# A change to a kernel

A Trainium2 kernel in raw Bass. Each change is traced through the code before it is run; then its result is given, and at the end why.

## The inputs

From the reference program:

~~~python
kernel_name = 'mk_lm_tower_d1_tok_ids768_r4_fb9ed2'
~~~

The reference program's inputs, by name, type and shape:

~~~text
x: int32 [32, 128]
mask_BS_i1_0: int32 [32, 128]
fside_BSS_graph: float32 [32, 128, 128]
L0_tok_tok_emb: float32 [30522, 192]
L0_tok_seg_emb: float32 [2, 192]
L0_tok_pos_emb: float32 [128, 192]
L0_tok_dense_w: float32 [192, 192]
L0_tok_dense_b: float32 [192]
L0_tok_ln_gamma: float32 [192]
L0_tok_ln_beta: float32 [192]
L0_attn_Wq: float32 [192, 768]
L0_attn_bq: float32 [768]
L0_attn_Wk: float32 [192, 768]
L0_attn_bk: float32 [768]
L0_attn_Wv: float32 [192, 768]
L0_attn_bv: float32 [768]
L0_attn_Wo: float32 [768, 192]
L0_attn_bo: float32 [192]
L0_ffn_Wr: float32 [8, 192]
L0_ffn_Wi: float32 [8, 768, 192]
L0_ffn_bi: float32 [8, 768]
L0_ffn_Wo: float32 [8, 192, 768]
L0_ffn_bo: float32 [8, 192]
~~~

## The kernel

This version passes the check below. Parts that the changes do not touch are left out, as marked.

~~~python
import concourse.bass as bass
from concourse import mybir
from contextlib import ExitStack
f32 = mybir.dt.float32
f32r = mybir.dt.float32r
bf16 = mybir.dt.bfloat16
i32 = mybir.dt.int32
u32 = mybir.dt.uint32
ALU = mybir.AluOpType
ACT = mybir.ActivationFunctionType
AX = mybir.AxisListType
P = 128
B, S, D = 32, 128, 192
DC = D // 2
NH, HD = 12, 64
A = NH * HD
HALF = 32
BAND = 2 * HALF + 1
G = 4
NG = B // G
SLOT = HALF + S
PITCH = NH * SLOT
HEAD_PAIRS = ((0, 4), (4, 6))
NE, F = 8, 768
# ... lines 25 to 40 stand in the diff
        value = eng.to_reg(value)
        eng.wait_ge(passed, 1)
    if not isinstance(value, int) or value > 0:
        eng.wait_ge(sem, value)
def exists(m):
    return not isinstance(m, int) or 0 <= m < B
def wait_count(eng, sem, value):
# ... lines 48 to 54 stand in the diff
    with ctx:
        def sb(name, shape, dt=f32):
            return ctx.enter_context(nc.sbuf_tensor(name, shape, dt))
        def sem(name):
            return ctx.enter_context(nc.semaphore(name))
        w_split = {m: qkv_split[:, i] for i, m in enumerate("qkv")}
        taken = [0]
        def part(a, b):
            at = taken[0]
# ... lines 64 to 68 left out
        seg0_pos = sb("seg0_pos", [P, D])
# ... lines 70 to 74 left out
        before = sb("before", [P, P], bf16)
        ones_bf = sb("ones_bf", [P, P], bf16)
        expert_i = sb("expert_i", [P, NE], i32)
        tile_i = sb("tile_i", [P, TILES], i32)
        step_i = sb("step_i", [P, STEPS], i32)
        token_i = sb("token_i", [P, B], i32)
        token_no = sb("token_no", [P, B])
        minus_half = sb("minus_half", [P, 1])
# ... lines 83 to 89 stand in the diff
        graph = [sb(f"graph{k}", [P, S]) for k in range(G)]
        seg_part = [sb(f"seg_part{k}", [P, D]) for k in range(2)]
        seg_pos = [sb(f"seg_pos{k}", [P, D]) for k in range(2)]
        emb = [sb(f"emb{k}", [P, D]) for k in range(2)]
        aggT = sb("aggT", [DC + 1, 2, S])
# ... lines 95 to 107 left out
        x_cat = [sb(f"x_cat{k}", [P, 4, P]) for k in range(2)]
        h_res = sb("h_res", [P, B, D])
        xT = sb("xT", [P, 4, G * S], f32r)
        qT, kT = part(A // P, G * S), part(A // P, G * S)
        score = [part(NH, S) for k in range(2)]
        up_raw = part(1, F)[:, 0, :]
        prob = [part(NH, S) for k in range(3)]
# ... lines 115 to 121 stand in the diff
        band_max0 = [sb(f"band_max0_{k}", [P, NH]) for k in range(2)]
        e_zero = [sb(f"e_zero{k}", [P, NH]) for k in range(2)]
# ... lines 124 to 129 left out
        h2 = [sb(f"h2_{k}", [P, D]) for k in range(2)]
        stats2 = sb("stats2", [P, 6])
        mv2 = sb("mv2", [P, 2])
        ve2 = sb("ve2", [P, 1])
        rstd2 = sb("rstd2", [P, 1])
        row_a = [sb(f"row_a{k}", [P, ROW]) for k in range(2)]
        row_b = [sb(f"row_b{k}", [P, ROW]) for k in range(2)]
# ... lines 137 to 145 left out
        e_gap = sb("e_gap", [P, 1])
        one_e = sb("one_e", [P, 1])
# ... lines 148 to 166 left out
        ps_probT = [ctx.enter_context(nc.psum_tensor(f"ps_probT{i}", [P, 512], f32)) for i in range(2)]
        ps_o = ctx.enter_context(nc.psum_tensor("ps_o", [P, 1024], f32))
        ps_a = ctx.enter_context(nc.psum_tensor("ps_a", [P, 512], f32))
        ps_x = ctx.enter_context(nc.psum_tensor("ps_x", [P, 512], f32))
# ... lines 171 to 178 left out
        ps_x2T = ps_agg
# ... lines 180 to 185 left out
        w_in = {m: sem(f"w{m}_in") for m in "qkv"}
        pad_zero = sem("pad_zero")
        setup_pool = sem("setup_pool")
# ... lines 189 to 199 stand in the diff
        wv_lo = sem("wv_lo")
# ... lines 201 to 203 left out
        seg_done = sem("seg_done")
        emb_done = sem("emb_done")
# ... lines 206 to 216 left out
        x_lo = sem("x_lo")
# ... lines 218 to 221 left out
        v_mm = [sem("v_mm_low"), sem("v_mm_high")]
        v_ev = [sem("v_ev_low"), sem("v_ev_high")]
        score_mm = sem("score_mm")
        score_ev = sem("score_ev")
        shear_out = sem("shear_out")
# ... lines 227 to 232 left out
        probT_mm = sem("probT_mm")
        probT_ev = sem("probT_ev")
        probT2_ev = sem("probT2_ev")
        oT_mm = sem("oT_mm")
        oT_ev = sem("oT_ev")
        rowb_x = sem("rowb_x")
# ... lines 239 to 248 left out
        placed = sem("placed")
        rank_free = sem("rank_free")
        row_done = sem("row_done")
# ... lines 252 to 272 left out
        def _(sp):
# ... lines 274 to 289 left out
            for m, raw in (("q", qT), ("k", kT), ("v", v)):
                w, flat = dram["w" + m], raw[:].rearrange("p a b -> p (a b)")
                sp.dma_start(flat[:, 0:A], w[0:P]).then_inc(w_in[m], 16)
                sp.dma_start(flat[0:64, A:2 * A], w[P:D]).then_inc(w_in[m], 16)
                sp.dma_start(flat[64:P, A:2 * A], w[0:64]).then_inc(w_in[m], 16)
                sp.dma_start(flat[:, 2 * A:3 * A], w[64:D]).then_inc(w_in[m], 16)
                for p in (64, 96):
                    sp.dma_start(bias_row[m][p:p + 1, :], dram["b" + m].rearrange("(o n) -> o n", o=1)).then_inc(w_in[m], 16)
            sp.dma_start(w_router[:], dram["router"].rearrange("(c p) e -> p c e", p=DC)).then_inc(const_in, 16)
            sp.dma_start(w_o[:], dram["wo"].rearrange("(c p) e -> p c e", p=P)).then_inc(const_in, 16)
            sp.wait_ge(setup_pool, CONSTANTS)
            sp.dma_start(shear[0:P * PITCH].rearrange("(n h m) -> n h m", h=NH, m=SLOT)[:, :, 0:HALF],
# ... lines 302 to 309 stand in the diff
                sp.dma_start(out[bass.ds(m * S, S), :], h2[k % 2][:]).then_inc(out_free[k % 2], 16)
            def shift(c, k):
                wait_apart(sp, setup_pool, score_ev, 2 * c + 2)
                sp.dma_start(shear[0:P * PITCH].rearrange("(n h m) -> n h m", h=NH, m=SLOT)[:, :, HALF:SLOT],
# ... lines 314 to 339 stand in the diff
            def load_up(e):
# ... lines 341 to 343 left out
                elif e == 2:
# ... lines 345 to 363 stand in the diff
                    for k in range(G):
                        wait_apart(sp, setup_pool, agg_mm, n + k + 1)
                        load_graph(n + 4 + k, k)
                for k in range(G):
# ... lines 368 to 375 left out
                        shift(c, k)
# ... lines 377 to 383 stand in the diff
            group(1)
            with sp.Fori(2, NG - 1) as g:
                group(g)
# ... lines 387 to 394 stand in the diff
        def _(pool):
            setup = [0]
            def made(ins):
                setup[0] += 1
                ins.then_inc(setup_pool, 1)
                pool.wait_ge(setup_pool, setup[0])
            made(pool.memset(ids[:, B:B + G], 0))
# ... lines 402 to 447 left out
            def stage_seg(g):
                wait_apart(pool, setup_pool, seg_done, 4 * g + 4)
                pool.tensor_copy(seg4[:], seg_f[:, bass.ds(4 * g + 4, G)]).then_inc(staged, 1)
                wait_apart(pool, setup_pool, staged, 2 * g + 4)
            def stage_ids(g):
                pool.tensor_copy(ids4[:], ids[:, bass.ds(4 * g + 8, G)]).then_inc(staged, 1)
                wait_apart(pool, setup_pool, staged, 2 * g + 5)
            def subtract_max(n, k):
                wait_apart(pool, setup_pool, max_done, 2 * n + 2)
                band = prob[k][:, :, 0:BAND]
# ... lines 458 to 472 stand in the diff
                                            row[k % 2][:], None).then_inc(free[k % 2], 16)
# ... lines 474 to 476 left out
            made(pool.memset(ident[:], 0.0))
            made(pool.affine_select(out=ident[:], in_=ident[:], compare_op=ALU.not_equal, fill=1.0, base=0,
                                    pattern=[[-1, P]], channel_multiplier=1))
            for k in range(2):
                made(pool.memset(x_cat[k][:, 3, :], 0.0))
                made(pool.memset(x_cat[k][:, 3, 64:65], 1.0))
                made(pool.memset(x_cat[k][:, 3, 96:97], 1.0))
            made(pool.iota(expert_i[:], pattern=[[1, NE]], base=0, channel_multiplier=0))
            made(pool.tensor_copy(expert_no[:], expert_i[:]))
            made(pool.iota(token_i[:], pattern=[[S, B]], base=0, channel_multiplier=1))
            made(pool.tensor_copy(token_no[:], token_i[:]))
            made(pool.tensor_scalar(route[:], expert_no[:], float(REGION), None, ALU.mult))
            made(pool.memset(ones_bf[:], 1.0))
            made(pool.memset(before[:], 1.0))
# ... lines 491 to 497 stand in the diff
                    embed(k, k)
# ... lines 499 to 512 left out
            for i, free in enumerate(rowa_free + rowb_free):
                pool.dma_start(rows[NOWHERE + i:NOWHERE + i + 1, 0:P], ident[0:1, :]).then_inc(free, 16)
            pool.iota(tile_i[:], pattern=[[1, TILES]], base=0, channel_multiplier=0).then_inc(later, 1)
            pool.iota(step_i[:], pattern=[[P, STEPS]], base=0, channel_multiplier=0).then_inc(later, 1)
            pool.memset(filler[:], 0.0).then_inc(later, 1)
            pool.wait_ge(later, 3)
# ... lines 519 to 525 stand in the diff
            pool.tensor_copy(ids4[:], ids[:, G:2 * G]).then_inc(staged, 1)
# ... lines 527 to 590 left out
        def _(act):
# ... lines 592 to 599 left out
            def x_t(a, k):
                act.wait_ge(xt_mm, a + 1)
                act.activation(xT[:, :, k * S:(k + 1) * S], ps_x[:].rearrange("p (c s) -> p c s", s=S),
                               ACT.Copy).then_inc(xt_ev, 1)
            def high(m, raw):
                act.wait_ge(w_in[m], 16 * 6)
                act.activation(w_split[m][:, 0:3, :].rearrange("p c n -> p (c n)"),
                               raw[:].rearrange("p a b -> p (a b)")[:, 0:3 * A], ACT.Copy).then_inc(w_hi, 1)
                act.wait_ge(setup_dve, 4)
                for p in (64, 96):
                    act.activation(w_split[m][p:p + 1, 4, :], bias_row[m][p:p + 1, :], ACT.Copy).then_inc(w_hi, 1)
# ... lines 611 to 632 left out
            def prob_t(n, k, u):
                act.wait_ge(probT_mm, 3 * n + u + 1)
                act.activation(probT[:, 4 * u:4 * u + 4, :], ps_probT[(3 * k + u) % 2][:].rearrange("p (h s) -> p h s", s=S),
                               ACT.Copy).then_inc(probT2_ev, 1)
            def fill(n, k):
                act.wait_ge(norm_done, 5 * n + 4)
# ... lines 639 to 649 stand in the diff
                act.activation(oT[:, c0:c1, :], ps_oT[:, c0:c1, :], ACT.Copy).then_inc(oT_ev, 1)
            def x2_t(n):
                act.wait_ge(x2T_mm, n + 1)
                act.activation(x2T[:], ps_x2T, ACT.Copy).then_inc(x2T_ev, 1)
            def exp_gap(n):
                act.wait_ge(choice, 8 * n + 8)
                act.activation(e_gap[:], gap[:], ACT.Exp).then_inc(e_gap_done, 1)
            act.wait_ge(setup_pool, EARLY)
# ... lines 658 to 733 left out
        def _(dve):
# ... lines 735 to 750 left out
            def x_parts(a, k):
# ... lines 752 to 754 left out
                cat = x_cat[k % 2][:].rearrange("p c s -> p (c s)")
# ... lines 756 to 791 left out
            def residual2(n, k):
# ... lines 793 to 795 left out
                dve.tensor_tensor(h2[k % 2][:], ps_attn, h_res[:, bass.ds(n, 1), :].rearrange("p o d -> p (o d)"),
                                  ALU.add).then_inc(h2_done, 1)
                dve.wait_ge(h2_done, 3 * n + 1)
                dve.bn_stats(stats2[:], h2[k % 2][:]).then_inc(h2_done, 1)
                wait_apart(dve, setup_pool, h2_done, 3 * n + 2)
                dve.bn_aggr(mv2[:], stats2[:]).then_inc(h2_done, 1)
# ... lines 802 to 808 stand in the diff
                dve.tensor_copy(logits[:], ps_logits).then_inc(choice, 1)
# ... lines 810 to 821 left out
            def place(n, k):
# ... lines 823 to 827 left out
                dve.tensor_tensor(pick1[:], where[:], is_1[:], ALU.mult).then_inc(placed, 1)
                dve.tensor_tensor(pick2[:], where[:], is_2[:], ALU.mult).then_inc(placed, 1)
                dve.wait_ge(placed, 9 * n + 3)
                dve.tensor_reduce(pos_f[:, 0:1], pick1[:], AX.X, ALU.add).then_inc(placed, 1)
                dve.tensor_reduce(pos_f[:, 1:2], pick2[:], AX.X, ALU.add).then_inc(placed, 1)
                dve.wait_ge(placed, 9 * n + 5)
                dve.wait_ge(rowb_free[k % 2], 8 * (n - k) + 16 * (k // 2) + 16)
                dve.tensor_copy(pos[k % 2][:], pos_f[:]).then_inc(placed, 1)
# ... lines 836 to 844 stand in the diff
            dve.memset(aggT[DC:DC + 1], 1.0).then_inc(setup_dve, 1)
# ... lines 846 to 945 left out
        def _(pe):
# ... lines 947 to 962 left out
            def turn_x(a, k, c=None):
                pe.wait_ge(x_lo, a + 1)
                wait_count(pe, xt_ev, a)
                if c is not None:
                    pe.wait_ge(v_ev[1], c + 1)
                    if exists(c - 4):
                        pe.wait_ge(choice, 8 * c - 31)
                for c in range(4):
                    mm = pe.transpose(ps_x[:, c * S:(c + 1) * S], x_cat[k % 2][:, c, :], ident[:])
                mm.then_inc(xt_mm, 1)
# ... lines 973 to 985 left out
            def values(n, k, half):
                for i, (cx, cw) in enumerate(TERMS):
                    mm = pe.matmul(ps_v[half][:, 0:A // 2], xT[:, cx, k * S:(k + 1) * S],
# ... lines 989 to 1001 left out
            def scores(g, k, u):
# ... lines 1003 to 1009 left out
                for i in range(i0, i1):
                    for o in range(2):
                        mm = pe.matmul(ps_score[:, o, i - i0, :], qT[64 * o:64 * o + 64, i, k * S:(k + 1) * S],
                                       kT[64 * o:64 * o + 64, i, k * S:(k + 1) * S], start=True, stop=True)
                mm.then_inc(score_mm, 1)
            def turn_prob(n, k, u):
# ... lines 1016 to 1023 left out
                for h in range(4 * u, 4 * u + 4):
                    mm = pe.transpose(ps_probT[i % 2][:, (h % 4) * S:(h % 4 + 1) * S], prob[k][:, h, :], ident[:])
                mm.then_inc(probT_mm, 1)
            def weigh(n, k, u):
                if u == 0:
                    pe.wait_ge(probT_ev, n + 1)
                else:
                    pe.wait_ge(probT2_ev, 2 * n + u)
                if u == 0:
                    pe.wait_ge(v_ev[0], n + 1)
                    pe.wait_ge(v_ev[1], n + 1)
                if u == 2:
                    wait_count(pe, h2_done, 3 * n - 2)
                for h in range(4 * u, 4 * u + 4):
                    r = 64 * (h % 2)
                    mm = pe.matmul(ps_oT[r:r + 64, h // 2, :], v[:, k, h * HD:(h + 1) * HD], probT[:, h, :],
                                   start=True, stop=True)
                if u:
                    mm.then_inc(oT_mm, 1)
            def output(n):
                pe.wait_ge(oT_ev, 2 * n + 2)
                for c in range(A // P):
                    mm = pe.matmul(ps_attn, oT[:, c, :], w_o[:, c, :], start=c == 0, stop=c == A // P - 1)
                mm.then_inc(attn_mm, 1)
            def turn_x2(n, k, mixed):
                pe.wait_ge(x2_done, n + 1)
                pe.wait_ge(h0_done, 3 * mixed - 2)
# ... lines 1051 to 1057 stand in the diff
                pe.wait_ge(xt_ev, turned)
# ... lines 1059 to 1061 left out
                for c in range(2):
                    mm = pe.matmul(ps_logits, x2T[:, c, :], w_router[:, c, :], start=c == 0, stop=c == 1)
                mm.then_inc(logit_mm, 1)
# ... lines 1065 to 1139 left out
            with pe.Fori(2, NG - 1) as g:
                group(g)
            group(NG - 1)
# ... lines 1143 to 1149 stand in the diff
        def sb(name, shape, dt=f32):
# ... lines 1151 to 1164 stand in the diff
        yw = [sb(f"yw{k}", [P, D]) for k in range(2)]
        token = [sb(f"token{k}", [P, 1], i32) for k in range(2)]
        ps_xT = ctx.enter_context(nc.psum_tensor("ps_xT", [P, 512], f32))
# ... lines 1168 to 1184 stand in the diff
        hT_ev = sem("hT_ev")
        y_mm = sem("y_mm")
# ... lines 1187 to 1391 stand in the diff
            return ctx.enter_context(nc.sbuf_tensor(name, shape, dt))
        shared = [sb("route", [P, NE]), sb("ident", [P, P]), sb("tile_row", [P, TILES]), sb("step", [P, STEPS]),
                  sb("filler", [P, ROW]), sb("row_of", [P, TILES], i32), sb("expert_of", [P, TILES], i32),
                  sb("end_of", [P, NE], i32)]
# ... lines 1396 to 1402 stand in the diff
           L0_tok_dense_b, L0_tok_ln_gamma, L0_tok_ln_beta, L0_attn_Wq, L0_attn_bq, L0_attn_Wk, L0_attn_bk,
# ... lines 1404 to 1412 left out
    arrays = {
# ... lines 1414 to 1418 left out
        "attn_bo": as_is(L0_attn_bo), "router": turned(L0_ffn_Wr, 1, 0), "wi": turned(L0_ffn_Wi, 0, 2, 1),
        "bi": as_is(L0_ffn_bi), "wout": turned(L0_ffn_Wo, 0, 2, 1), "bo": as_is(L0_ffn_bo),
    }
    nc = bacc.Bacc("TRN2", target_bir_lowering=False, num_devices=1)
    dram = {n: nc.dram_tensor(f"in_{n}", a.shape, mb.dt.from_np(a.dtype), kind="ExternalInput").ap()
# ... lines 1424 to 1430 stand in the diff
    return r.results[0]["out_rows"].reshape(B, S, D)
~~~

## The check

Each version is built for the chip and then run in the instruction-level simulator with its race detector on. The run must end, and the outputs must be finite and agree with the reference within bounds. A version can fail by a data race, a semaphore race, a deadlock, NaN or inf, wrong values, a read of memory that it has not written, or a refusal by the build. The simulator fills memory that was never written with NaN and refuses most reads of bytes that still belong to an earlier tile. The race detector takes semaphore waits and drains, with what follows from them, as order. Queue order serves between TensorE's matmuls and transposes, except in the row-tile case below; on another engine it does not order a compute instruction's write after an earlier compute instruction's read, whatever the distance. It also counts as data races, when nothing orders them, two engines on one PSUM bank and 32-partition quadrant, reads included; two matmuls from different row tiles of one tiling mode into one bank and quadrant; and two Pool instructions in which different Q7 cores both read or both write the same 16 partitions, the cores being counted from each operand's start partition. A wait on an engine's compute instruction covers its earlier compute instructions. Most reads of SBUF or PSUM bytes last written under another tensor's name are refused, padding included.

## Change 1, to the kernel above

~~~diff
--- before.py
+++ after.py
@@ -25,16 +25,18 @@
 FC = F // P
 T = B * S
 REGION = T + P
-LOAD_AT = (30, 31, 32, 33, 34, 35)
-EARLY_EXPERTS = len(LOAD_AT)
+LOAD_AT = (30, 31, 32, 33, 33, 34, 34, 35)
 ROW = D + 2
 NOWHERE = NE * REGION
 TILES = (2 * T + NE * (P - 1)) // P
 NO_TOKEN = 2 * T
 STEPS = T // P
-EARLY, CONSTANTS = 6, 24
+EARLY, CONSTANTS = 6, 23
 KC = 5
-ROOM = (NE - 3) * KC * F
+KU = 4
+PARTS = 2 + 5
+ROOM = 25 * F
+UP_TERMS = ((0, 0, P), (1, 1, P), (2, 0, P), (0, 2, P), (3, 3, 66))
 TERMS = ((0, 0), (1, 1), (2, 2), (0, 3), (3, 4))
 def wait_apart(eng, passed, sem, value):
     if not isinstance(value, int):
@@ -48,7 +50,7 @@
     if not isinstance(value, int) or value > 0:
         eng.wait_ge(sem, value)
 def attention_block(nc, dram, shared):
-    route, ident, tile_row, step, filler, row_of, expert_of, end_of, w_in_all, qkv_split, room = shared
+    route, ident, tile_row, step, filler, row_of, expert_of, end_of, w_in_all, weights_in, qkv_split, room = shared
     x_ids, mask, graphT = dram["ids"], dram["mask"], dram["graphT"]
     out, shear, rows = dram["out"], dram["shear"], dram["rows"]
     ctx = ExitStack()
@@ -83,7 +85,7 @@
         ids = sb("ids", [P, B + G], i32)
         seg_i = sb("seg_i", [P, B + G], i32)
         seg_f = sb("seg_f", [P, B + G])
-        up_hi = sb("up_hi", [DC + 1, F], f32r)
+        up_hi = sb("up_hi", [P, F], f32r)
         ids4 = sb("ids4", [P, G], i32)
         seg4 = sb("seg4", [P, G])
         tok = [sb(f"tok{k}", [P, D]) for k in range(G)]
@@ -115,7 +117,6 @@
         v = part(G, A)
         prob.append(part(NH, S))
         assert taken[0] == ROOM
-        zeros = prob[3][:].rearrange("p (o h) s -> p o (h s)", o=2)[:, 0, :]
         bias_row = {m: s_[:].rearrange("p (o h) s -> p o (h s)", o=2)[:, o, :]
                     for m, s_, o in (("q", score[0], 0), ("k", score[0], 1), ("v", score[1], 0))}
         band_max = sb("band_max", [P, NH])
@@ -189,11 +190,9 @@
         setup_dve = sem("setup_dve")
         later = sem("later")
         plan = sem("plan")
-        zeros_out = sem("zeros_out")
         raw_in = sem("raw_in")
         raw_hi_done = sem("raw_hi_done")
         raw_lo_done = sem("raw_lo_done")
-        w_in_done = sem("w_in_done")
         split_out = sem("split_out")
         w_hi = sem("w_hi")
         w_lo = sem("w_lo")
@@ -302,8 +301,6 @@
                          prob[0][:, :, 0:HALF]).then_inc(pad_zero, 16)
             sp.dma_start(shear[P * PITCH:P * PITCH + HALF].rearrange("(o m) -> o m", o=1),
                          prob[0][0:1, 0, 0:HALF]).then_inc(pad_zero, 16)
-            sp.dma_start(dram["w_up"][:, 4, 64:P, :].rearrange("e p f -> p e f"),
-                         zeros[0:64].unsqueeze(1).broadcast_to([64, NE, F])).then_inc(zeros_out, 16)
             sp.wait_ge(pad_zero, 32)
             def store_h2(m, k):
                 wait_apart(sp, setup_pool, h2_done, 3 * m + 1)
@@ -314,26 +311,25 @@
                              score[k % 2][:]).then_inc(shear_out, 16)
                 wait_apart(sp, setup_pool, shear_out, 16 * c + 16)
                 wait_apart(sp, setup_pool, probT_mm, 3 * c - 9)
-                if isinstance(c, int) and c == 3:
-                    sp.wait_ge(zeros_out, 16)
                 sp.dma_start(prob[k][:, :, 0:BAND],
                              bass.AP(shear.tensor, 0, [[PITCH + 1, P], [SLOT, NH], [1, BAND]])).then_inc(band_in, 16)
             def load_raw(e, c):
-                value = 176 * e + 64 * c
+                value = 16 * PARTS * e + 32 * c
                 if not isinstance(value, int) or value > 0:
                     wait_apart(sp, setup_pool, split_out, value)
-                sp.dma_start(up_raw[0:DC], dram["wi"][bass.ds(e, 1), c * DC:(c + 1) * DC, :].rearrange("o p f -> (o p) f")
+                rows_ = (P, 64)[c]
+                sp.dma_start(up_raw[0:rows_], dram["wi"][bass.ds(e, 1), c * P:c * P + rows_, :].rearrange("o p f -> (o p) f")
                              ).then_inc(raw_in, 16)
                 if c:
-                    sp.dma_start(up_raw[DC:DC + 1], dram["bi"][bass.ds(e, 1), :]).then_inc(raw_in, 16)
+                    sp.dma_start(up_raw[64:65], dram["bi"][bass.ds(e, 1), :]).then_inc(raw_in, 16)
             def store_split(e, c):
                 wait_apart(sp, setup_pool, raw_lo_done, 2 * e + c + 1)
                 hi, lo = up_hi, up_raw
                 if c == 0:
-                    parts = ((hi, 0, 96, 0, 0), (hi, 0, 64, 1, 64), (hi, 64, 96, 2, 0), (lo, 0, 96, 3, 0))
+                    parts = ((hi, 0, P, 0, 0), (lo, 0, P, 2, 0))
                 else:
-                    parts = ((hi, 0, 32, 0, 96), (hi, 32, 96, 1, 0), (hi, 0, 96, 2, 32), (lo, 0, 32, 3, 96),
-                             (lo, 32, 96, 4, 0), (hi, 96, 97, 4, 64), (lo, 96, 97, 4, 96))
+                    parts = ((hi, 0, 64, 1, 0), (hi, 0, 64, 1, 64), (lo, 0, 64, 3, 0), (hi, 64, 65, 3, 64),
+                             (lo, 64, 65, 3, 65))
                 for src, r0, r1, chunk, at in parts:
                     sp.dma_start(dram["w_up"][bass.ds(e, 1), chunk, at:at + r1 - r0, :].rearrange("o p f -> (o p) f"),
                                  src[r0:r1].bitcast(f32)).then_inc(split_out, 16)
@@ -345,19 +341,22 @@
                     for m in range(2):
                         sp.wait_ge(v_mm[m], B)
                 elif e < 5:
+                    sp.wait_ge(v_mm[0], B)
+                    sp.wait_ge(v_mm[1], B)
+                    sp.wait_ge(score_mm, 2 * B)
+                elif e == 5:
                     sp.wait_ge(score_mm, 2 * B)
                     sp.wait_ge(shear_out, 16 * B)
-                elif e == 5:
-                    sp.wait_ge(split_out, 176 * NE)
-                    sp.wait_ge(probT_mm, 3 * (B - 3))
                 elif e == 6:
-                    sp.wait_ge(probT_mm, 3 * (B - 1))
-                    sp.wait_ge(oT_mm, 2 * (B - 3))
+                    sp.wait_ge(shear_out, 16 * B)
+                    sp.wait_ge(split_out, 16 * PARTS * NE)
                 else:
-                    sp.wait_ge(probT_mm, 3 * B)
-                    sp.wait_ge(oT_mm, 2 * B)
-                sp.dma_start(w_in_all[:, e].bitcast(f32), dram["w_up"][e].rearrange("c p f -> p c f")
-                             ).then_inc(w_in_done, 16)
+                    sp.wait_ge(probT_mm, 3 * (B - 2))
+                if e == 0:
+                    sp.wait_ge(split_out, 16 * PARTS * (NE - 2))
+                sp.dma_start(w_in_all[:, e, 0:3].bitcast(f32), dram["w_up"][e, 0:3].rearrange("c p f -> p c f")
+                             ).then_inc(weights_in[e], 16)
+                sp.dma_start(w_in_all[0:66, e, 3].bitcast(f32), dram["w_up"][e, 3, 0:66]).then_inc(weights_in[e], 16)
             def group(g):
                 n = 4 * g
                 if exists(n + 4):
@@ -377,7 +376,7 @@
                     if exists(c) and k % 2 == 0:
                         load_raw(g, k // 2)
                     if isinstance(g, int):
-                        for e in range(EARLY_EXPERTS):
+                        for e in range(NE):
                             if LOAD_AT[e] == c:
                                 load_up(e)
             group(0)
@@ -387,8 +386,7 @@
             group(NG - 1)
             group(NG)
             group(NG + 1)
-            sp.wait_ge(split_out, 176 * NE)
-            sp.wait_ge(w_in_done, 16 * EARLY_EXPERTS)
+            sp.wait_ge(split_out, 16 * PARTS * NE)
             for k in range(2):
                 sp.wait_ge(out_free[k], 16 * (B // 2 + 1))
         @block.gpsimd
@@ -458,15 +456,16 @@
                 pool.tensor_tensor(band, band, all_heads(band_max0[k % 2]), ALU.subtract).then_inc(sub_done, 1)
             def low_raw(e, c):
                 wait_apart(pool, setup_pool, raw_hi_done, 2 * e + c + 1)
-                pool.tensor_tensor(up_raw[0:DC + c].bitcast(f32r), up_raw[0:DC + c], up_hi[0:DC + c].bitcast(f32),
+                n = (P, 65)[c]
+                pool.tensor_tensor(up_raw[0:n].bitcast(f32r), up_raw[0:n], up_hi[0:n].bitcast(f32),
                                    ALU.subtract).then_inc(raw_lo_done, 1)
             def rstd2_(n):
                 rstd(h2_done, 3 * n + 3, mv2, ve2, rstd2, 1e-5, h2_rstd, n)
             def scatter(n, k):
                 wait_apart(pool, setup_pool, placed, 9 * n + 9)
-                pool.tensor_copy(row_a[k % 2][:, D + 1:D + 2], token_no[:, bass.ds(n, 1)]).then_inc(row_done, 1)
+                pool.tensor_copy(row_a[k % 2][:, 1:2], token_no[:, bass.ds(n, 1)]).then_inc(row_done, 1)
                 wait_apart(pool, setup_pool, rowb_x, n + 1)
-                pool.tensor_copy(row_b[k % 2][:, D + 1:D + 2], token_no[:, bass.ds(n, 1)]).then_inc(row_done, 1)
+                pool.tensor_copy(row_b[k % 2][:, 1:2], token_no[:, bass.ds(n, 1)]).then_inc(row_done, 1)
                 wait_apart(pool, setup_pool, row_done, 2 * n + 2)
                 for row, free, c in ((row_a, rowa_free, 0), (row_b, rowb_free, 1)):
                     pool.indirect_dma_start(rows, bass.IndirectOffsetOnAxis(ap=pos[k % 2][:, c:c + 1], axis=0),
@@ -491,7 +490,6 @@
             made(pool.affine_select(out=before[:], in_=before[:], compare_op=ALU.is_ge, fill=0.0, base=-1,
                                     pattern=[[1, P]], channel_multiplier=-1))
             made(pool.memset(prob[0][:, :, 0:HALF], 0.0))
-            made(pool.memset(zeros, 0.0))
             assert setup[0] == CONSTANTS
             for k in range(G + 2):
                 if 2 <= k < G:
@@ -519,7 +517,7 @@
             pool.tensor_copy(tile_no[:], tile_i[:]).then_inc(later, 1)
             pool.tensor_scalar(base[:], expert_no[:], float(REGION), None, ALU.mult).then_inc(later, 1)
             pool.tensor_copy(step[:], step_i[:]).then_inc(later, 1)
-            pool.memset(filler[:, D + 1:D + 2], float(NO_TOKEN)).then_inc(later, 1)
+            pool.memset(filler[:, 1:2], float(NO_TOKEN)).then_inc(later, 1)
             pool.wait_ge(later, 4)
             pool.tensor_scalar(tile_row[:], tile_no[:], float(P), None, ALU.mult).then_inc(later, 1)
             pool.wait_ge(emb_done, 2 * G)
@@ -639,11 +637,12 @@
                 act.activation(prob[k][:, :, BAND:S], all_heads(p_zero, S - BAND), ACT.Copy).then_inc(fill_done, 1)
             def high_raw(e, c):
                 act.wait_ge(raw_in, 48 * e + (16, 48)[c])
-                act.activation(up_hi[0:DC + c], up_raw[0:DC + c], ACT.Copy).then_inc(raw_hi_done, 1)
+                n = (P, 65)[c]
+                act.activation(up_hi[0:n], up_raw[0:n], ACT.Copy).then_inc(raw_hi_done, 1)
             def copy_row(n, k):
                 act.wait_ge(x2_done, n + 1)
                 act.wait_ge(rowb_free[k % 2], 8 * (n - k) + 16 * (k // 2) + 16)
-                act.activation(row_b[k % 2][:, 0:D], row_a[k % 2][:, 0:D], ACT.Copy).then_inc(rowb_x, 1)
+                act.activation(row_b[k % 2][:, 2:ROW], row_a[k % 2][:, 2:ROW], ACT.Copy).then_inc(rowb_x, 1)
             def o_t(n, half):
                 act.wait_ge(oT_mm, 2 * n + half + 1)
                 c0, c1 = ((0, 4), (4, 6))[half]
@@ -802,7 +801,7 @@
             def norm2(n, k):
                 dve.wait_ge(h2_rstd, 2 * n + 2)
                 dve.wait_ge(rowa_free[k % 2], 8 * (n - k) + 16 * (k // 2) + 16)
-                dve.tensor_scalar(row_a[k % 2][:, 0:D], h2[k % 2][:], mv2[:, 0:1], rstd2[:, 0:1],
+                dve.tensor_scalar(row_a[k % 2][:, 2:ROW], h2[k % 2][:], mv2[:, 0:1], rstd2[:, 0:1],
                                   ALU.subtract, ALU.mult).then_inc(x2_done, 1)
             def choose(n):
                 dve.wait_ge(logit_mm, n + 1)
@@ -836,9 +835,9 @@
                 dve.wait_ge(e_gap_done, n + 1)
                 dve.tensor_scalar(one_e[:], e_gap[:], 1.0, None, ALU.add).then_inc(placed, 1)
                 dve.wait_ge(placed, 9 * n + 7)
-                dve.reciprocal(row_a[k % 2][:, D:D + 1], one_e[:]).then_inc(placed, 1)
+                dve.reciprocal(row_a[k % 2][:, 0:1], one_e[:]).then_inc(placed, 1)
                 dve.wait_ge(placed, 9 * n + 8)
-                dve.tensor_tensor(row_b[k % 2][:, D:D + 1], row_a[k % 2][:, D:D + 1], e_gap[:], ALU.mult).then_inc(placed, 1)
+                dve.tensor_tensor(row_b[k % 2][:, 0:1], row_a[k % 2][:, 0:1], e_gap[:], ALU.mult).then_inc(placed, 1)
             dve.sem_inc(rank_free, 1)
             for s_ in out_free:
                 dve.sem_inc(s_, 16)
@@ -1051,7 +1050,7 @@
                 if exists(n + 4):
                     pe.wait_ge(v_ev[0], n + 5)
                 for c in range(2):
-                    mm = pe.transpose(ps_x2T[:, c, :], row_a[k % 2][:, c * DC:(c + 1) * DC], ident[:])
+                    mm = pe.transpose(ps_x2T[:, c, :], row_a[k % 2][:, 2 + c * DC:2 + (c + 1) * DC], ident[:])
                 mm.then_inc(x2T_mm, 1)
             def router(n, turned):
                 pe.wait_ge(x2T_ev, n + 1)
@@ -1143,7 +1142,7 @@
             group(NG)
             group(NG + 1)
 def expert_block(nc, dram, shared):
-    route, ident, tile_row, step, filler, row_of, expert_of, end_of, w_in_all = shared[:9]
+    route, ident, tile_row, step, filler, row_of, expert_of, end_of, w_in, weights_in = shared[:10]
     out, rows = dram["out"], dram["rows"]
     ctx = ExitStack()
     with ctx:
@@ -1151,14 +1150,13 @@
             return ctx.enter_context(nc.sbuf_tensor("ffn_" + name, shape, dt))
         def sem(name):
             return ctx.enter_context(nc.semaphore("ffn_" + name))
-        w_in = w_in_all
         w_out = sb("w_out", [P, NE, FC, D])
         out_b = sb("out_b", [P, NE, D])
         RING = 4
-        x = [sb(f"x{k}", [P, ROW]) for k in range(RING)]
-        tail = [sb(f"tail{k}", [P, ROW - D]) for k in range(RING)]
-        x_cat = [sb(f"x_cat{k}", [P, 4, P]) for k in range(2)]
-        xT = [sb(f"xT{k}", [P, 4, P], f32r) for k in range(2)]
+        AHEAD = 2
+        x = [sb(f"x{k}", [P, ROW + 64]) for k in range(RING)]
+        tail = [sb(f"tail{k}", [P, 2]) for k in range(RING)]
+        xT = [sb(f"xT{k}", [P, 4, P], f32r) for k in range(RING)]
         h = [sb(f"h{k}", [P, F]) for k in range(2)]
         hT = sb("hT", [P, FC, P])
         y = [sb(f"y{k}", [P, D]) for k in range(2)]
@@ -1168,17 +1166,16 @@
         ps_h = [ctx.enter_context(nc.psum_tensor(f"ps_h{k}", [P, 1024], f32)) for k in range(2)]
         ps_hT = ctx.enter_context(nc.psum_tensor("ps_hT", [P, 1024], f32))
         ps_y = ctx.enter_context(nc.psum_tensor("ps_y", [P, 512], f32))
-        weights_in = [sem(f"weights_in{e}") for e in range(NE)]
+        ps_xA, ps_xB = ps_xT[:, 0:P], ps_xT[:, P:2 * P]
         w_ready = sem("w_ready")
         b_ready = sem("b_ready")
+        ones_made = sem("ones_made")
+        filled = sem("filled")
+        x_in = [sem(f"x_in{k}") for k in range(RING)]
+        tail_done = sem("tail_done")
+        xT_mm = sem("xT_mm")
         x_hi = sem("x_hi")
         x_lo = sem("x_lo")
-        started = sem("started")
-        made_d = sem("made_d")
-        filled = sem("filled")
-        x_in = [sem(f"x_in{k}") for k in range(RING)]
-        xT_mm = sem("xT_mm")
-        xT_ev = sem("xT_ev")
         h_mm = sem("h_mm")
         gelu_done = sem("gelu_done")
         hT_mm = sem("hT_mm")
@@ -1187,205 +1184,182 @@
         y_done = sem("y_done")
         added = sem("added")
         block = ctx.enter_context(nc.Block())
-        def load_out(e):
-            nc.sync.dma_start(w_out[:, e], dram["wout"][e].rearrange("(c p) n -> p c n", p=P)).then_inc(weights_in[e], 16)
-        def load_in(e):
-            nc.sync.dma_start(w_in[:, e].bitcast(f32), dram["w_up"][e].rearrange("c p f -> p c f")
-                              ).then_inc(weights_in[e], 16)
         def fill_rows(eng, experts):
             for e in experts:
                 at = eng.value_load(end_of[0:1, e:e + 1], min_val=0, max_val=NE * REGION - P)
                 eng.dma_start(rows[bass.ds(at, P), :], filler[:]).then_inc(filled, 16)
         @block.sync
         def _(sp):
-            sp.sem_inc(started, 1)
+            def load_out(e):
+                sp.dma_start(w_out[:, e], dram["wout"][e].rearrange("(c p) n -> p c n", p=P)).then_inc(weights_in[e], 16)
+            def ready(e):
+                sp.wait_ge(weights_in[e], 48)
+                sp.sem_inc(w_ready, 1)
+            def load_x(t):
+                k = t % RING
+                if t >= RING:
+                    sp.wait_ge(xT_mm, t - RING + 1)
+                    sp.wait_ge(tail_done, t - RING + 1)
+                at = sp.value_load(row_of[0:1, t:t + 1], min_val=0, max_val=NOWHERE)
+                sp.dma_start(x[k][:, 0:ROW], rows[bass.ds(at, P), :]).then_inc(x_in[k], 16)
+                sp.dma_start(x[k][:, ROW:ROW + 64], rows[bass.ds(at, P), ROW - 64:ROW]).then_inc(x_in[k], 16)
             fill_rows(sp, range(0, NE, 2))
             load_out(0)
             sp.wait_ge(filled, 16 * (NE + 1))
-            def ready(e):
-                sp.wait_ge(weights_in[e], 16 if e < EARLY_EXPERTS else 32)
-                sp.sem_inc(w_ready, 1)
-            def load(t, k):
-                at = sp.value_load(row_of[0:1, bass.ds(t, 1)], min_val=0, max_val=NOWHERE)
-                sp.dma_start(x[k][:], rows[bass.ds(at, P), :]).then_inc(x_in[k], 16)
-            for k in range(RING):
-                load(k, k)
+            for t in range(RING):
+                load_x(t)
             load_out(1)
             sp.dma_start(out_b[:], bass.AP(dram["bo"].tensor, 0, [[0, P], [D, NE], [1, D]])).then_inc(b_ready, 16)
+            for e in range(2, NE):
+                load_out(e)
             ready(0)
-            for t in range(3):
-                sp.wait_ge(x_lo, 2 * t + 2)
-                load(t + RING, t)
-                load_out(t + 2)
-            for e in range(5, NE):
-                load_out(e)
-            for e in range(EARLY_EXPERTS, NE):
-                load_in(e)
+            for t in range(RING, RING + 2):
+                load_x(t)
             for e in range(1, NE):
                 ready(e)
-            sp.wait_ge(x_lo, 2 * 3 + 2)
-            load(3 + RING, 3)
-            with sp.Fori(1, TILES // RING - 1) as r:
-                for k in range(RING):
-                    t = RING * r + k
-                    wait_apart(sp, started, x_lo, 2 * t + 2)
-                    load(t + RING, k)
-            for t in range(TILES // RING * RING, TILES):
-                sp.wait_ge(x_lo, 2 * (t - RING) + 2)
-                load(t, t % RING)
+            for t in range(RING + 2, TILES):
+                load_x(t)
         @block.gpsimd
         def _(pool):
-            def add(t, k):
-                wait_apart(pool, started, y_done, 3 * t + 3)
+            def add(t):
+                k = t % 2
+                pool.wait_ge(y_done, 3 * t + 3)
                 pool.indirect_dma_start(out, bass.IndirectOffsetOnAxis(ap=token[k][:], axis=0), yw[k][:], None,
                                         bounds_check=T - 1, oob_is_err=False, compute_op=ALU.add).then_inc(added, 16)
-                wait_apart(pool, started, added, 16 * t + 16)
-            with pool.Fori(0, TILES // 2) as r:
-                for k in range(2):
-                    add(2 * r + k, k)
-            add(TILES - 1, (TILES - 1) % 2)
+                pool.wait_ge(added, 16 * t + 16)
+            for t in range(TILES):
+                add(t)
         @block.scalar
         def _(act):
             fill_rows(act, range(1, NE, 2))
             act.dma_start(rows[NOWHERE:NOWHERE + P, :], filler[:]).then_inc(filled, 16)
-            def split(t, k, kx):
-                act.wait_ge(x_in[kx], 16 * (t // RING) + 16 if isinstance(t, int) else 4 * (t - kx) + 16)
-                wait_count(act, xT_mm, t - 1)
-                cat = x_cat[k][:].rearrange("p c s -> p (c s)")
-                act.activation(cat[:, 0:D].bitcast(f32r), x[kx][:, 0:D], ACT.Copy).then_inc(x_hi, 1)
-                act.activation(cat[:, 2 * D:2 * D + 64].bitcast(f32r), x[kx][:, P:D], ACT.Copy).then_inc(x_hi, 1)
-            def x_t(t, k):
+            def high(t):
+                k = t % RING
                 act.wait_ge(xT_mm, t + 1)
-                act.activation(xT[k][:], ps_xT[:].rearrange("p (c s) -> p c s", s=P), ACT.Copy).then_inc(xT_ev, 1)
-            def gelu(t, k):
+                if t >= RING:
+                    act.wait_ge(h_mm, t - RING + 1)
+                act.activation(xT[k][:, 0:2, :], ps_xT[:, 0:2 * P].rearrange("p (c s) -> p c s", s=P),
+                               ACT.Copy).then_inc(x_hi, 1)
+                act.activation(xT[k][0:64, 3, :], ps_xB[0:64], ACT.Copy).then_inc(x_hi, 1)
+            def gelu(t):
                 act.wait_ge(h_mm, t + 1)
-                act.activation(h[k][:], ps_h[k][:, 0:F], ACT.Gelu).then_inc(gelu_done, 1)
-            act.wait_ge(made_d, 4)
-            split(0, 0, 0)
-            split(1, 1, 1)
-            x_t(0, 0)
-            x_t(1, 1)
-            split(2, 0, 2)
-            gelu(0, 0)
-            def turn(t, k, kx):
-                gelu(t, k)
-                x_t(t + 1, 1 - k)
-                split(t + 2, k, kx)
-            with act.Fori(0, (TILES - 3) // 4) as r:
-                for k in range(4):
-                    turn(4 * r + 1 + k, (k + 1) % 2, (k + 3) % 4)
-            for t in range((TILES - 3) // 4 * 4 + 1, TILES - 2):
-                turn(t, t % 2, (t + 2) % 4)
-            gelu(TILES - 2, (TILES - 2) % 2)
-            x_t(TILES - 1, (TILES - 1) % 2)
-            gelu(TILES - 1, (TILES - 1) % 2)
+                if t >= 2:
+                    act.wait_ge(hT_mm, 2 * t - 2)
+                act.activation(h[t % 2][:], ps_h[t % 2][:, 0:F], ACT.Gelu).then_inc(gelu_done, 1)
+            for t in range(AHEAD):
+                high(t)
+            for t in range(TILES):
+                if t + AHEAD < TILES:
+                    high(t + AHEAD)
+                gelu(t)
         @block.vector
         def _(dve):
-            for k in range(2):
-                dve.memset(x_cat[k][:, 3, 64:P], 0.0).then_inc(made_d, 1)
-                dve.wait_ge(made_d, 2 * k + 1)
-                dve.memset(x_cat[k][:, 3, 64:P:32], 1.0).then_inc(made_d, 1)
-            def low(t, k, kx):
+            for k in range(RING):
+                dve.memset(xT[k][64:66, 3, :].bitcast(f32), 1.0).then_inc(ones_made, 1)
+            def keep_tail(t):
+                k = t % RING
+                dve.wait_ge(x_in[k], 32 * (t // RING) + 32)
+                if t >= RING:
+                    dve.wait_ge(y_done, 3 * (t - RING) + 3)
+                dve.tensor_copy(tail[k][:], x[k][:, 0:2]).then_inc(tail_done, 1)
+            def low(t):
+                k = t % RING
                 dve.wait_ge(x_hi, 2 * t + 2)
-                cat = x_cat[k][:].rearrange("p c s -> p (c s)")
-                dve.tensor_tensor(cat[:, D:2 * D], x[kx][:, 0:D], cat[:, 0:D], ALU.subtract).then_inc(x_lo, 1)
-                if not isinstance(t, int) or t >= RING:
-                    dve.wait_ge(y_done, 3 * t + 3 - 3 * RING)
-                dve.tensor_copy(tail[kx][:], x[kx][:, D:ROW]).then_inc(x_lo, 1)
+                dve.tensor_tensor(xT[k][:, 2, :], ps_xA, xT[k][:, 0, :].bitcast(f32), ALU.subtract).then_inc(x_lo, 1)
+                dve.tensor_tensor(xT[k][64:P, 1, :], ps_xB[64:P], xT[k][64:P, 1, :].bitcast(f32),
+                                  ALU.subtract).then_inc(x_lo, 1)
             def h_t(t):
-                for half in range(2):
+                for half, (c0, c1) in enumerate(((0, 4), (4, 6))):
                     dve.wait_ge(hT_mm, 2 * t + half + 1)
-                    c0, c1 = ((0, 4), (4, 6))[half]
+                    if t:
+                        dve.wait_ge(y_mm, t)
                     dve.tensor_copy(hT[:, c0:c1, :], ps_hT[:, c0 * P:c1 * P].rearrange("p (c s) -> p c s", s=P)).then_inc(hT_ev, 1)
-            def add_bias(t, k):
-                e = dve.value_load(expert_of[0:1, bass.ds(t, 1)], min_val=0, max_val=NE - 1)
+            def add_bias(t):
+                k = t % 2
+                e = dve.value_load(expert_of[0:1, t:t + 1], min_val=0, max_val=NE - 1)
                 dve.wait_ge(y_mm, t + 1)
-                dve.tensor_tensor(y[k][:], ps_y[:, k * 256:k * 256 + D],
+                dve.tensor_tensor(y[k][:], ps_y[:, 0:D],
                                   out_b[:, bass.ds(e, 1), :].rearrange("p o n -> p (o n)"), ALU.add).then_inc(y_done, 1)
-            def weigh(t, k, kx):
+            def weigh(t):
+                k, kx = t % 2, t % RING
                 dve.wait_ge(y_done, 3 * t + 1)
-                if not isinstance(t, int) or t >= 2:
-                    dve.wait_ge(added, 16 * t - 16)
+                if t >= 2:
+                    dve.wait_ge(added, 16 * (t - 2) + 16)
                 dve.tensor_scalar(yw[k][:], y[k][:], tail[kx][:, 0:1], None, ALU.mult).then_inc(y_done, 1)
                 dve.tensor_copy(token[k][:], tail[kx][:, 1:2]).then_inc(y_done, 1)
-            def turn(t, k):
-                low(t + 2, k % 2, (k + 2) % 4)
-                add_bias(t - 1, (k - 1) % 2)
+            for t in range(AHEAD):
+                keep_tail(t)
+                low(t)
+            dve.wait_ge(b_ready, 16)
+            for t in range(TILES):
+                if t + AHEAD < TILES:
+                    keep_tail(t + AHEAD)
+                if t:
+                    add_bias(t - 1)
+                if t + AHEAD < TILES:
+                    low(t + AHEAD)
                 h_t(t)
-                weigh(t - 1, (k - 1) % 2, (k - 1) % 4)
-            low(0, 0, 0)
-            low(1, 1, 1)
-            dve.wait_ge(b_ready, 16)
-            low(2, 0, 2)
-            h_t(0)
-            for t in range(1, 4):
-                turn(t, t % 4)
-            with dve.Fori(1, (TILES - 2) // 4) as r:
-                for k in range(4):
-                    turn(4 * r + k, k)
-            for t in range((TILES - 2) // 4 * 4, TILES - 2):
-                turn(t, t % 4)
-            for t in range(TILES - 2, TILES):
-                add_bias(t - 1, (t - 1) % 2)
-                h_t(t)
-                weigh(t - 1, (t - 1) % 2, (t - 1) % 4)
-            add_bias(TILES - 1, (TILES - 1) % 2)
-            weigh(TILES - 1, (TILES - 1) % 2, (TILES - 1) % 4)
+                if t:
+                    weigh(t - 1)
+            add_bias(TILES - 1)
+            weigh(TILES - 1)
         @block.tensor
         def _(pe):
-            def turn_x(t, k):
-                pe.wait_ge(x_lo, 2 * t + 1)
-                wait_count(pe, xT_ev, t)
-                for c in range(4):
-                    mm = pe.transpose(ps_xT[:, c * P:(c + 1) * P], x_cat[k][:, c, :], ident[:])
-                mm.then_inc(xT_mm, 1)
+            def turn_x(t):
+                k = t % RING
+                pe.wait_ge(x_in[k], 32 * (t // RING) + 32)
+                if t:
+                    pe.wait_ge(x_lo, 2 * (t - 1) + 2)
+                pe.transpose(ps_xA, x[k][:, 2:2 + P], ident[:])
+                pe.transpose(ps_xB, x[k][:, 2 + P:2 + 2 * P], ident[:]).then_inc(xT_mm, 1)
             def expert(t):
-                return pe.value_load(expert_of[0:1, bass.ds(t, 1)], min_val=0, max_val=NE - 1)
-            def up(t, k, e):
+                return pe.value_load(expert_of[0:1, t:t + 1], min_val=0, max_val=NE - 1)
+            def up(t, e):
+                k = t % RING
                 pe.wait_ge(w_ready, e + 1)
-                pe.wait_ge(xT_ev, t + 1)
+                pe.wait_ge(x_lo, 2 * t + 2)
+                if t >= 2:
+                    pe.wait_ge(gelu_done, t - 1)
                 for c0, c1 in ((0, 512), (512, F)):
-                    for i, (cx, cw) in enumerate(TERMS):
-                        mm = pe.matmul(ps_h[k][:, c0:c1], xT[k][:, cx, :],
-                                       w_in[:, bass.ds(e, 1), cw, c0:c1].rearrange("p o f -> p (o f)"),
-                                       start=i == 0, stop=i == KC - 1)
+                    for i, (cx, cw, n) in enumerate(UP_TERMS):
+                        mm = pe.matmul(ps_h[t % 2][:, c0:c1], xT[k][0:n, cx, :],
+                                       w_in[0:n, bass.ds(e, 1), cw, c0:c1].rearrange("p o f -> p (o f)"),
+                                       start=i == 0, stop=i == len(UP_TERMS) - 1)
                 mm.then_inc(h_mm, 1)
-            def turn_h(t, k):
+            def turn_h(t):
                 for half, (c0, c1) in enumerate(((0, 4), (4, 6))):
                     if half == 0:
                         pe.wait_ge(gelu_done, t + 1)
+                    if t:
+                        pe.wait_ge(hT_ev, 2 * t - 1 + half)
                     for c in range(c0, c1):
-                        mm = pe.transpose(ps_hT[:, c * P:(c + 1) * P], h[k][:, c * P:(c + 1) * P], ident[:])
+                        mm = pe.transpose(ps_hT[:, c * P:(c + 1) * P], h[t % 2][:, c * P:(c + 1) * P], ident[:])
                     mm.then_inc(hT_mm, 1)
-            def down(t, k, e):
+            def down(t, e):
+                k = t % 2
+                if t:
+                    pe.wait_ge(y_done, 3 * (t - 1) + 1)
                 for c in range(FC):
                     if c in (0, 4):
                         pe.wait_ge(hT_ev, 2 * t + (1 if c == 0 else 2))
-                    mm = pe.matmul(ps_y[:, k * 256:k * 256 + D], hT[:, c, :],
+                    mm = pe.matmul(ps_y[:, 0:D], hT[:, c, :],
                                    w_out[:, bass.ds(e, 1), c, :].rearrange("p o n -> p (o n)"),
                                    start=c == 0, stop=c == FC - 1)
                 mm.then_inc(y_mm, 1)
-            turn_x(0, 0)
-            turn_x(1, 1)
-            up(0, 0, expert(0))
-            def turn(t, k):
-                turn_h(t - 1, k)
-                up(t, (k + 1) % 2, expert(t))
-                e = expert(t - 1)
-                turn_x(t + 1, k)
-                down(t - 1, k, e)
-            for t in (1, 2, 3, 4):
-                turn(t, (t - 1) % 2)
-            with pe.Fori(0, (TILES - 3 - 4) // 4) as r:
-                for k in range(4):
-                    turn(4 * r + 5 + k, k % 2)
-            for t in range(5 + (TILES - 3 - 4) // 4 * 4, TILES - 1):
-                turn(t, (t - 1) % 2)
-            turn_h(TILES - 2, (TILES - 2) % 2)
-            up(TILES - 1, (TILES - 1) % 2, expert(TILES - 1))
-            down(TILES - 2, (TILES - 2) % 2, expert(TILES - 2))
-            turn_h(TILES - 1, (TILES - 1) % 2)
-            down(TILES - 1, (TILES - 1) % 2, expert(TILES - 1))
+            pe.wait_ge(ones_made, RING)
+            for t in range(AHEAD):
+                turn_x(t)
+            for t in range(TILES):
+                if t:
+                    turn_h(t - 1)
+                up(t, expert(t))
+                e = expert(t - 1) if t else None
+                if t + AHEAD < TILES:
+                    turn_x(t + AHEAD)
+                if t:
+                    down(t - 1, e)
+            turn_h(TILES - 1)
+            down(TILES - 1, expert(TILES - 1))
 def tower(nc, dram):
     with ExitStack() as ctx:
         def sb(name, shape, dt=f32):
@@ -1396,7 +1370,8 @@
         with ExitStack() as first_user:
             qkv_split = first_user.enter_context(nc.sbuf_tensor("qkv_split", [P, 3, KC, A], f32r))
             room = first_user.enter_context(nc.sbuf_tensor("room", [P, ROOM], f32))
-        shared += [sb("w_in_all", [P, NE, KC, F], f32r), qkv_split, room]
+        weights_in = [ctx.enter_context(nc.semaphore(f"weights_in{e}")) for e in range(NE)]
+        shared += [sb("w_in_all", [P, NE + 2, KU, F], f32r), weights_in, qkv_split, room]
         attention_block(nc, dram, shared)
         expert_block(nc, dram, shared)
 def kernel(x, mask_BS_i1_0, fside_BSS_graph, L0_tok_tok_emb, L0_tok_seg_emb, L0_tok_pos_emb, L0_tok_dense_w,
@@ -1424,7 +1399,7 @@
             for n, a in arrays.items()}
     dram["out"] = nc.dram_tensor("out_rows", (T, D), f32, kind="ExternalOutput").ap()
     dram["shear"] = nc.dram_tensor("shear", (P * PITCH + HALF,), f32, kind="Internal").ap()
-    dram["w_up"] = nc.dram_tensor("w_up", (NE, KC, P, F), f32, kind="Internal").ap()
+    dram["w_up"] = nc.dram_tensor("w_up", (NE, KU, P, F), f32, kind="Internal").ap()
     dram["rows"] = nc.dram_tensor("rows", (NOWHERE + P, ROW), f32, kind="Internal").ap()
     tower(nc, dram)
     r = run_bass_kernel_spmd(nc, [{f"in_{n}": a for n, a in arrays.items()}], core_ids=[0])
~~~

### Trace

1. The hunks in order.
 - Constants: `LOAD_AT` has 8 entries, `CONSTANTS` is 23, `KU = 4`, `PARTS = 7`, `ROOM = 25 * F`, and `UP_TERMS` is new.
 - Attention: `up_hi` grows to 128 rows, and `zeros` with its DMA and memset is gone.
 - `load_raw`, `store_split`, `high_raw`, `low_raw` split 128 + 64 rows.
 - `load_up` loads all 8 experts and increments `weights_in[e]`.
 - The row layout becomes gate, token, x, so columns 0, 1 and 2:ROW.
 - Experts: loops are unrolled; x is transposed before the hi/lo split; `xT` is a ring of 4; `ps_y` has one slot.
 - Tower: `w_in_all` is `[P, NE + 2, KU, F]`, the semaphores move outside both blocks, and DRAM `w_up` has 4 chunks.

2. Is the overlay consistent? `w_in_all` is 10·4·F = 40F, and `qkv_split` (15F) plus `room` (25F) is 40F. In units of F: q 0-4, k 5-9, v weights 10-14, qT 15-18, kT 19-22, score0 23-24, score1 25-26, `up_raw` 27, prob0 28-29, prob1 30-31, prob2 32-33, v 34-37, prob3 38-39. The parts sum to 25F, so the assert holds. Expert e takes 4e to 4e+3, and the last 8F are never loaded or read.

3. Each overwrite against its last reader.
 - e0 and e1 cover q and k 5-7. Their own waits are in lines left out; the branch above `elif e == 2` is unchanged, and formerly e0 was exactly q and e1 exactly k.
 - e2 (8-11) is k and v weights: `v_mm` reaches B, after e1's wait on the same queue.
 - e3 (12-15) is v weights and qT: `v_mm` and `sp.wait_ge(score_mm, 2 * B)`.
 - e4 (16-19) is qT and kT: the same waits.
 - e5 (20-23) adds score0: `shear_out` 16·B.
 - e6 (24-27) is both scores and `up_raw`: `shear_out` 16·B and `split_out` 16·7·8 = 896.
 - e7 (28-31) is prob0 and prob1, last used by tokens 28 and 29. `turn_prob(29)` ends at 90, and the wait is 3·(B−2) = 90. This closes to the unit.

4. The split counts. `load_raw` waits 112e + 32c; part 0 has two DMAs (32), part 1 five (80), total 112. `raw_in` gets 16 then 32, matching 48e + 16 or 48. Row 64 holds the bias, and hi/lo cover 65 rows. The next write of `up_hi` follows `split_out`, `load_raw`, `raw_in`, so the stores have finished reading. Chunk 0 is hi 0-127, chunk 1 is hi 128-191 twice, chunk 2 is lo 0-127, chunk 3 is lo 128-191 plus two bias rows: 66 rows. No reader touches chunk 3 from row 66, since both the reload and the matmul stop at 66.

5. Could SP hang at the new waits? `load_raw(7, 1)` is at c = 30. Each part's store must be issued before the next load, two slots later, so store (7,1) is due by c = 32 on that pattern; its call site is left out. The 896 wait is at c = 34. At c = 35, 90 needs PE at token 29, and that needs at most h2 of token 28, hence the store of token 26. The tail ends at c = 39, so the store lag is at most 8 and token 27 has been stored. Expert 0's 672 is already below what `load_raw(7, 0)` waited for.

6. Does dropping the `w_in_done` wait let a load escape? `weights_in` lives in `tower`'s context across both blocks. It gets 32 from attention and 16 from `load_out`, and `ready` waits 48, the full total. `w_in_all` is not reused, so an in-flight load overwrites nothing of the second block.

7. Row layout. `norm2` writes 2:ROW, `reciprocal` 0:1, `scatter` 1:2, `copy_row` 2:ROW, `row_b` gate 0:1, `filler` 1:2, and `turn_x2` reads from 2. In the experts `tail` takes 0:2, with column 0 as weight and column 1 as token. Every producer and consumer has moved.

8. The arithmetic of `up`. x has 258 columns; 130:258 is x[128:192] twice, the second copy from `rows[..., ROW - 64:ROW]`. `ps_xB` therefore has the same 64 features in both halves. `high` writes hi into chunks 0 and 1 and into 0:64 of chunk 3; `low` writes lo into chunk 2 and the upper half of chunk 1. Terms: hi·hi, [hi;lo]·[hi;hi], lo·hi, hi·lo, and [hi;1;1]·[lo;bias hi;bias lo]. This is the three-product split with the bias. The memset of 64:66 precedes `pe.wait_ge(ones_made, RING)`, and nothing else writes there.

9. Bank order on `ps_xT`. PE fills it; ACT waits `xT_mm` t+1; DVE waits `x_hi` 2t+2, past both ACT reads; PE waits `x_lo` 2t before `turn_x(t)`. No two engines overlap. The others: `ps_h` by `gelu_done` t−1, `ps_hT` by `hT_ev` 2t−1+half (one bank per half), `ps_y` by `y_done` 3(t−1)+1. PSUM totals 1+4+2+1 = 8 banks. The 66-row matmul starts at row 0 and needs more than 64 rows, so it shares the full row tile.

10. SBUF reuse. `x[k]` is reloaded after `xT_mm` and `tail_done` t−3, both readers. `x_in[k]` counts two DMAs to 32 and cannot rise early, as the next load follows both waiters. `xT[k]` waits `h_mm` t−3. `h` waits `hT_mm` 2t−2, meaning `turn_h(t-2)`. `hT` waits `y_mm` t. `tail` waits `y_done` 3(t−4)+3. Is `y[t%2]`, rewritten by `add_bias(t)`, ordered after `weigh(t-2)` read it? `weigh(t-1)` already waited `y_done` 3t−2, which counts both instructions of `weigh(t-2)`. `yw` and `token` wait `added` 16(t−1).

11. Progress by hand. t=0: PE does `up(0)`, `turn_x(2)` (x_lo 4, from `low(1)`); ACT `high(2)`, `gelu(0)`; DVE `low(2)`, then `h_t(0)`. t=1: PE `turn_h(0)`, `up(1)`, `turn_x(3)` (x_lo 6, done), `down(0)`; DVE `add_bias(0)`, `low(3)`, `h_t(1)`. t=2: `turn_x(4)` needs `load_x(4)`, behind only `ready(0)`. Middle t: `turn_x(t+2)` needs `low(t+1)`, which stands in DVE turn t−1 after `add_bias(t-2)`, whose `down(t-2)` is in PE turn t−1. Last: TILES is 71, so `turn_x(70)`, `high(70)`, `low(70)` fall at t = 68, and the final `turn_h(70)`, `down(70)`, `add_bias(70)`, `weigh(70)` match. No cycle.

12. Legality and space. `low` takes one PSUM and one SBUF input; the Trainium skill's PSUM page allows at most one tensor input from PSUM. Partition starts are 0 and 64. The memset writes through an f32 view of an f32r tile; the weight DMA does the same with `w_in_all`, but whether the builder checks a memset so read, the Trainium skill does not say. Nor does it say how many registers 142 unrolled `value_load` calls on PE may hold. Expert SBUF is roughly 193 KB, below about 208 KiB.

13. Weighing. No fault was found. The riskiest new access is e7's load over prob0 and prob1, closed by `sp.wait_ge(probT_mm, 3 * (B - 2))`. What remains is the f32 memset, register use and the left-out placement of `store_split`. The forecast is that the version passes.

Verdict before the run: it passes the check (chance of passing: 77 in 100).

### Result

The version passed the check.

## Why change 1 passed

A near version failed with a data race:

~~~text
RaceCondition: Single-core race (core 0)
WRITE(room) without proper synchronization with prior op READ(seg0_pos) which is Pool instruction #18, but this WRITE is only synchronized with Pool instructions through #4. The current op is SDMA packets on HWDGE queue of SP (qSPDynamicHW) engines 0,1,2,3,4,5,6,7,8,9,10,11,12,13,14,15 (#26 on engine 0).
Prior Instruction I-582 :  PL TensorTensor wait:S[seg_done]>=1 out=[dt.float32@seg_pos0_set:[[192, 128], [1, 192]]] in=[dt.float32@seg_part0_set:[[192, 128], [1, 192]], dt.float32@seg0_pos_set:[[192, 128], [1, 192]]] op=AluOpType.add  update:S[emb_done]++1
[cut]
~~~

From that version to this one (the hunks that bear on the fault; 6 others are left out):

~~~diff
--- before.py
+++ after.py
@@ -1373,5 +1372,5 @@
             room = first_user.enter_context(nc.sbuf_tensor("room", [P, ROOM], f32))
         weights_in = [ctx.enter_context(nc.semaphore(f"weights_in{e}")) for e in range(NE)]
-        shared += [sb("w_in_all", [P, NE, KU, F], f32r), weights_in, qkv_split, room]
+        shared += [sb("w_in_all", [P, NE + 2, KU, F], f32r), weights_in, qkv_split, room]
         attention_block(nc, dram, shared)
         expert_block(nc, dram, shared)
~~~

The place where the near version broke is the size of `w_in_all`. `qkv_split` and `room` are allocated under `first_user`, released, and then overlaid by `w_in_all`, while attention goes on using them. Their widths are 15F and 25F, together 40F. Eight experts at `KU = 4` need only 32F. The line that keeps the overlay whole is `sb("w_in_all", [P, NE + 2, KU, F], f32r)`, which is 40F. The two extra slots hold no expert; they reserve the bytes that attention uses as `prob[2]`, `v` and `prob[3]`.

The near version had `[P, NE, KU, F]`. The last 8F of `room`, 24,576 bytes per partition, were then free for attention's later `sb` tensors. The message shows it: an SP DMA `WRITE(room)` meets Pool I-582 reading `seg0_pos`, two names on the same bytes. The DMA is likely the raw load of Wv into `v`, at 34F to 37F of the overlay; the message does not name it, and the allocation order is inferred. No wait orders the pair, because the code treats them as separate tensors. The rule of two unordered accesses to the same bytes comes from the message and the stated check; the sizes come from the code. The message ends at that pair, so the near version's other differing lines were not tested. The pass does not settle a chip run (not run).

The trace in hindsight. Step 2 decided it: 10·4·F = 40F against 15F + 25F, with 25F recounted from the parts. Step 2 is thin in one place: the last 8F are unused as expert weights, but its own list puts prob2, v and prob3 there, and it does not say what a shorter `w_in_all` would expose. Step 13 ranked the e7 load above this; its bound of 90 is right. Steps 3 and 5 rested partly on left-out lines: the waits of e0 and e1, and the call sites of `store_split` and `store_h2`. The pass settles, for this build and simulator, the f32 memset of an f32r tile, the 142 `value_load` calls on PE, and the absence of a deadlock.

To carry over. When a change shrinks a tensor that is laid over the freed space of others still in use, add up the widths of those others and check that the new tensor still covers them all, apart from what it needs for its own data.
